# A change to a kernel

A Trainium2 kernel in Tile for eight cores. Each change is traced through the code before it is run; then its result is given, and at the end why.

## The inputs

From the reference program:

~~~python
kernel_name = 'mk_seq_preln_d1_jaxref_r8_046dd5'
~~~

The reference program's inputs, by name, type and shape, before any split over the cores:

~~~text
L0_attn_hidden_states: bfloat16 [8, 512, 256]
L0_attn_q_w: bfloat16 [2048, 256]
L0_attn_q_b: bfloat16 [2048]
L0_attn_k_w: bfloat16 [2048, 256]
L0_attn_k_b: bfloat16 [2048]
L0_attn_v_w: bfloat16 [2048, 256]
L0_attn_v_b: bfloat16 [2048]
L0_attn_a_w: bfloat16 [16, 256]
L0_attn_a_b: bfloat16 [16]
L0_attn_b_w: bfloat16 [16, 256]
L0_attn_b_b: bfloat16 [16]
L0_attn_og_w: bfloat16 [2048, 256]
L0_attn_o_w: bfloat16 [256, 2048]
L0_attn_o_b: bfloat16 [256]
L0_ffn_w_fc: bfloat16 [640, 256]
L0_ffn_w_proj: bfloat16 [256, 640]
~~~

## The kernel

This version passes the check below.

~~~python
import concourse.bass as bass
import concourse.tile as tile
from concourse import mybir
from concourse.masks import make_identity
F32 = mybir.dt.float32
BF16 = mybir.dt.bfloat16
AF = mybir.ActivationFunctionType
ALU = mybir.AluOpType
NH, D, H, L = 16, 128, 256, 512
NT = L // 128
HF = 640
NF = HF // 128
BLOCKS = [(0, 1), (2,), (3,)]
NB = len(BLOCKS)
LN_EPS = 1e-5
NORM_EPS2 = float(D) * 1e-24
def input_shard_spec():
    return {"L0_attn_hidden_states": (("core_a", "core_b", "hbm"), None, None)}
def kernel(tc, ins, outs):
    nc = tc.nc
    x_d = ins["L0_attn_hidden_states"][0]
    out_d = outs[0]
    import contextlib
    with contextlib.ExitStack() as es:
        cst = es.enter_context(tc.sbuf_pool(name="cst", bufs=1))
        wk = es.enter_context(tc.sbuf_pool(name="wk", bufs=4))
        ps = es.enter_context(tc.psum_pool(name="ps", bufs=4))
        dr = es.enter_context(tc.tile_pool(name="dr", bufs=1, space=bass.MemoryType.DRAM))
        def mm(shape, dtype=F32, name="mm"):
            return ps.tile(shape, dtype, tag="mm", name=name)
        def opb(c, shape, name="op"):
            return ps.tile(shape, F32, tag=f"op{c}", name=name, bufs=1)
        ET = mybir.EngineType
        es.enter_context(tc.manual_schedule(engines={ET.PE, ET.Activation, ET.DVE, ET.Pool, ET.SP}))
        xt = cst.tile([128, NT, H], BF16, name="xt")
        xv = x_d.rearrange("(t p) f -> p t f", p=128)
        nc.sync.dma_start(out=xt[:, 0:2, :], in_=xv[:, 0:2, :])
        nc.scalar.dma_start(out=xt[:, 2:4, :], in_=xv[:, 2:4, :])
        qkb_row = cst.tile([32, D], BF16, name="qkb_row")
        nc.scalar.dma_start(out=qkb_row[0:16, :], in_=ins["L0_attn_q_b"][:].rearrange("(h d) -> h d", d=D))
        nc.scalar.dma_start(out=qkb_row[16:32, :], in_=ins["L0_attn_k_b"][:].rearrange("(h d) -> h d", d=D))
        wT = {}
        for nm in ("q", "k", "v", "og"):
            wT[nm] = cst.tile([128, 2, NH * D], BF16, name=f"w{nm}T")
        bwT = cst.tile([128, 2, NH], BF16, name="bwT")
        owT = cst.tile([128, NH, H], BF16, name="owT")
        fcT = cst.tile([128, 2, HF], BF16, name="fcT")
        pjT = cst.tile([128, NF, H], BF16, name="pjT")
        vb = cst.tile([128, NH * D], BF16, name="vb")
        ob = cst.tile([128, H], BF16, name="ob")
        bb = cst.tile([128, NH], BF16, name="bb")
        def wload(nm, g):
            sl = slice(g * 512, (g + 1) * 512)
            nc.sync.dma_start_transpose(out=wT[nm][:, :, sl], in_=ins[f"L0_attn_{nm}_w"][sl, :])
        def owload(g):
            nc.sync.dma_start_transpose(out=owT[:, g * 4:(g + 1) * 4, :],
                                        in_=ins["L0_attn_o_w"][:, g * 512:(g + 1) * 512])
        def wrest(nm):
            dst, src = {"fc": (fcT, "L0_ffn_w_fc"), "pj": (pjT, "L0_ffn_w_proj"),
                        "bw": (bwT, "L0_attn_b_w")}[nm]
            nc.sync.dma_start_transpose(out=dst[:], in_=ins[src][:, :])
        wload("q", 0)
        wload("k", 0)
        wrest("bw")
        nc.sync.dma_start(out=bb[:], in_=ins["L0_attn_b_b"][:].partition_broadcast(128))
        for g in range(1, 4):
            wload("q", g)
            wload("k", g)
        wload("v", 0)
        wload("og", 0)
        nc.sync.dma_start(out=vb[:], in_=ins["L0_attn_v_b"][:].partition_broadcast(128))
        nc.sync.dma_start(out=ob[:], in_=ins["L0_attn_o_b"][:].partition_broadcast(128))
        wrest("fc")
        wrest("pj")
        wload("og", 1)
        wload("v", 1)
        owload(0)
        owload(1)
        late = [lambda: (wload("og", 2), wload("v", 2), owload(2)),
                lambda: (wload("og", 3), wload("v", 3), owload(3)), lambda: None, lambda: None]
        wz = cst.tile([128, 512], BF16, name="wz")
        nc.vector.memset(wz[:], 0.0)
        eps_t = cst.tile([128, 1], F32, name="eps_t")
        nc.vector.memset(eps_t[:], LN_EPS)
        ones_c = cst.tile([128, 1], BF16, name="ones_c")
        nc.vector.memset(ones_c[:], 1.0)
        ones_f = cst.tile([128, 128], F32, name="ones_f")
        nc.gpsimd.memset(ones_f[:], 1.0)
        ptz = [cst.tile([128, 8, 128], BF16, name=f"pt{i}") for i in range(2)]
        for one in ptz:
            nc.gpsimd.memset(one[:], 0.0)
        dummy = cst.tile([128, 1], F32, name="dummy")
        nc.scalar.activation(dummy[:], eps_t[:], AF.Sqrt)
        ident = cst.tile([128, 128], BF16, name="ident")
        make_identity(nc, ident[:])
        mask = cst.tile([128, 64], BF16, name="mask")
        nc.gpsimd.memset(mask[:], 1.0)
        for c in range(2):
            half = mask[c * 64:(c + 1) * 64, :]
            nc.gpsimd.affine_select(out=half, in_=half, compare_op=ALU.is_ge, fill=0.0, base=0,
                                    pattern=[[1, 64]], channel_multiplier=-1)
        def warm(n, cols=512):
            wps = mm([128, 512], name="warm")
            for _ in range(n):
                nc.tensor.matmul(wps[:, 0:cols], lhsT=wz[:, 0:128], rhs=wz[:, 0:cols], start=True, stop=True)
        warm(10)
        I32 = mybir.dt.int32
        def rsqrt_steps(eng, w, y, n, nm):
            ti = wk.tile([128, n], I32, name=f"nt{nm}", bufs=2)
            a = wk.tile([128, n], F32, name=f"na{nm}", bufs=2)
            eng.tensor_scalar(ti[:], w.bitcast(I32), 1, None, ALU.arith_shift_right)
            yield
            eng.tensor_scalar(y.bitcast(I32), ti[:], -1.0, 1597463007.0, ALU.mult, ALU.add)
            yield
            for _ in range(2):
                eng.tensor_tensor(a[:], y, y, ALU.mult)
                yield
                eng.scalar_tensor_tensor(a[:], a[:], -0.5, w, ALU.mult, ALU.mult)
                yield
                eng.scalar_tensor_tensor(y, a[:], 1.5, y, ALU.add, ALU.mult)
                yield
        def normalize(eng, dst, src, mean, rs):
            if eng == "act":
                nb = wk.tile([128, 1], F32, name="nb")
                nc.vector.scalar_tensor_tensor(nb[:], mean, -1.0, rs, ALU.mult, ALU.mult)
                nc.scalar.activation(dst, src, AF.Identity, scale=rs, bias=nb[:])
            else:
                eng.tensor_scalar(dst, src, mean, rs, ALU.subtract, ALU.mult)
        hsT = cst.tile([128, 2, L], BF16, name="hsT")
        mv1 = cst.tile([128, NT, 2], F32, name="mv1")
        rs1 = cst.tile([128, NT], F32, name="rs1")
        st1 = wk.tile([128, NT, 6], F32, name="st1", bufs=1)
        def stats(*ts):
            for t in ts:
                nc.vector.bn_stats(out=st1[:, t, :], in_=xt[:, t, :])
        def aggr(*ts):
            for t in ts:
                nc.vector.bn_aggr(out=mv1[:, t, :], in_=st1[:, t, :])
        def std(half):
            hl = slice(2 * half, 2 * half + 2)
            nc.scalar.activation(rs1[:, hl], mv1[:, hl, 1], AF.Sqrt, bias=eps_t[:])
        def rstd(half):
            hl = slice(2 * half, 2 * half + 2)
            nc.vector.reciprocal(rs1[:, hl], rs1[:, hl])
        def norm_T(t, copy):
            hs = wk.tile([128, H], BF16, name="hs1")
            normalize(nc.vector, hs[:], xt[:, t, :], mv1[:, t, 0:1], rs1[:, t:t + 1])
            tp = mm([128, 2, 128], BF16, name="tp1")
            for kb in range(2):
                nc.tensor.transpose(tp[:, kb, :], hs[:, kb * 128:(kb + 1) * 128], ident[:])
            copy(hsT[:, :, t * 128:(t + 1) * 128], tp[:])
        stats(0, 1)
        aggr(0, 1)
        std(0)
        stats(2, 3)
        rstd(0)
        aggr(2, 3)
        std(1)
        norm_T(0, nc.scalar.copy)
        warm(1, 256)
        norm_T(1, nc.scalar.copy)
        rstd(1)
        warm(1, 256)
        norm_T(2, nc.scalar.copy)
        norm_T(3, nc.vector.tensor_copy)
        bps = opb(0, [128, 512], name="bps")[:].bitcast(BF16)[:, 0:32]
        nc.tensor.transpose(bps, qkb_row[:], ident[0:32, 0:32])
        qkb = cst.tile([128, 32], F32, name="qkb")
        nc.vector.tensor_copy(qkb[:], bps)
        side = []
        def pull(n, big=False):
            for _ in range(n):
                ready = [one for one in side if one[1] == 0 or (big and one[1] < 0)]
                for one in side:
                    if one[1] > 0:
                        one[1] -= 1
                for one in sorted(ready, key=lambda one: (one[2], one[3] == turn[0])):
                    try:
                        if one[1] < 0:
                            big = False
                        one[1] = next(one[0]) or 0
                        turn[0] += 1
                        one[3] = turn[0]
                        break
                    except StopIteration:
                        side.remove(one)
        turn = [1]
        def add(gen, rank=1):
            side.append([gen, 0, rank, 0])
        qT = cst.tile([128, NH, L], BF16, name="qT")
        kT = cst.tile([128, NH, L], BF16, name="kT")
        ssq = {}
        rn = cst.tile([128, 4, 2, 4, NT], F32, name="rn")
        rqd = dr.tile([64, 128], BF16, name="rqd")
        rqbc = cst.tile([128, NH, L], BF16, name="rqbc")
        sqs = {}
        K_ON_DVE = (0, 1, 2, 3, 5, 8, 11, 14)
        Q_SQ_DVE = (4, 7, 9, 12, 14, 15)
        def qk_proj(h):
            pp = []
            for j in range(2):
                p = (opb(j, [128, L], name="qk") if h % 3 == 2 else mm([128, L], name="qk"))[:]
                pp.append(p)
            w = L // 2 if h == 0 else L
            for c in range(0, L, w):
                for j, nm in enumerate("qk"):
                    for kb in range(2):
                        nc.tensor.matmul(pp[j][:, c:c + w], lhsT=wT[nm][:, kb, h * D:(h + 1) * D],
                                         rhs=hsT[:, kb, c:c + w], start=kb == 0, stop=kb == 1,
                                         skip_group_check=True)
            for j, dst in enumerate((qT, kT)):
                p = pp[j]
                bias = qkb[:, j * 16 + h:j * 16 + h + 1]
                if j == 1 and h in K_ON_DVE:
                    nc.vector.tensor_scalar(dst[:, h, :], p, bias, None, ALU.add)
                    pull(1)
                else:
                    nc.scalar.activation(dst[:, h, :], p, AF.Identity, bias=bias)
        xob = cst.tile([128, NT, H], BF16, name="xob")
        def qk_sq(h):
            for j in (1, 0):
                dst = (qT, kT)[j]
                sq = wk.tile([128, L], BF16, name=f"sq{j}")
                eng = nc.gpsimd if j == 0 and h not in Q_SQ_DVE else nc.vector
                eng.tensor_tensor(sq[:], dst[:, h, :], dst[:, h, :], ALU.mult)
                if eng is nc.vector:
                    pull(1)
                sqs[h, j] = sq
        def qk_sums(h):
            if h % 4 == 0:
                ssq[h // 4] = ps.tile([128, 2, 4, NT], F32, name="ssq", tag="y", bufs=2)
            for j in (1, 0):
                sq = sqs.pop((h, j))
                for t in range(NT):
                    nc.tensor.matmul(ssq[h // 4][:, j, h % 4, t:t + 1], lhsT=sq[:, t * 128:(t + 1) * 128],
                                     rhs=ones_c[:], start=True, stop=True)
        bz = cst.tile([128, NT, NH], F32, name="bz")
        beta = cst.tile([128, NH, NT], F32, name="beta")
        rkb = cst.tile([128, NH, NT], F32, name="rkb")
        def norm_begin(g):
            w = wk.tile([128, 32], F32, name="nw", bufs=2)
            nc.vector.tensor_scalar(w[:], ssq[g][:].rearrange("p a h t -> p (a h t)"), NORM_EPS2, None,
                                    ALU.max)
            return w
        def norm_steps(g, w):
            y = rn[:, g, :, :, :].rearrange("p a h t -> p (a h t)")
            yield from rsqrt_steps(nc.vector, w[:], y, 32, "n")
            rqb = wk.tile([128, 16], BF16, name="rqb", bufs=2)
            nc.vector.tensor_copy(rqb[:], rn[:, g, 0, :, :].rearrange("p h t -> p (h t)"))
            nc.vector.tensor_tensor(rkb[:, g * 4:(g + 1) * 4, :], rn[:, g, 1, :, :],
                                    beta[:, g * 4:(g + 1) * 4, :], ALU.mult)
            yield 6
            rqp = mm([16, 128], BF16, name="rqp")
            nc.tensor.transpose(rqp[:], rqb[:], ident[:])
            yield 2
            rqs = wk.tile([16, 128], BF16, name="rqs", bufs=2)
            nc.vector.tensor_copy(rqs[:], rqp[:])
            nc.sync.dma_start(out=rqd[g * 16:(g + 1) * 16, :], in_=rqs[:])
            src = rqd[g * 16:(g + 1) * 16, :].rearrange("a b -> (a b)")
            nc.sync.dma_start(out=rqbc[:, g * 4:(g + 1) * 4, :].rearrange("p h l -> p (h l)"),
                              in_=src.partition_broadcast(128))
            late.pop(0)()
            yield
        def beta_logits():
            bp = mm([128, NT, NH], name="bp")
            for t in range(NT):
                for kb in range(2):
                    nc.tensor.matmul(bp[:, t, :], lhsT=hsT[:, kb, t * 128:(t + 1) * 128], rhs=bwT[:, kb, :],
                                     start=kb == 0, stop=kb == 1)
            nc.vector.tensor_tensor(bz[:], bp[:], bb[:].unsqueeze(1).to_broadcast([128, NT, NH]), ALU.add)
        def betas():
            nc.scalar.activation(beta[:].rearrange("p h t -> p t h"), bz[:], AF.Softplus)
        tern = {}
        fsc = cst.tile([128, 1], F32, name="fsc")
        def tern_steps(w, nm, nap):
            wf = w[:].rearrange("p a b -> p (a b)")
            n = wf.shape[1]
            C = n // 5
            lo = cst.tile([128, n], BF16, name=f"lo{nm}")
            I16 = mybir.dt.int16
            nc.vector.tensor_scalar(lo[:].bitcast(I16), wf.bitcast(I16), 0x7FFF, None, ALU.bitwise_and)
            yield nap
            p = mm([128, 1], name=f"abp{nm}")
            for c in range(n // 128):
                nc.tensor.matmul(p[:], lhsT=lo[:, c * 128:(c + 1) * 128], rhs=ones_c[:], start=c == 0,
                                 stop=c == n // 128 - 1)
            yield 1
            s = cst.tile([128, 1], F32, name=f"abs{nm}")
            nc.vector.tensor_copy(s[:], p[:])
            yield nap
            p = mm([128, 1], name=f"abt{nm}")
            nc.tensor.matmul(p[:], lhsT=ones_f[:], rhs=s[:], start=True, stop=True)
            yield 1
            m = cst.tile([128, 1], F32, name=f"mean{nm}")
            nc.vector.tensor_scalar(m[:], p[:], 1.0 / (n * 128), 1e-5, ALU.mult, ALU.max)
            yield
            th = cst.tile([128, 2], F32, name=f"th{nm}")
            nc.vector.tensor_scalar(th[:, 0:1], m[:], 0.7, None, ALU.mult)
            nc.vector.tensor_scalar(th[:, 1:2], m[:], -0.7, None, ALU.mult)
            yield -1
            nc.vector.tensor_scalar(lo[:], wf, th[:, 1:2], None, ALU.is_lt)
            yield -1
            nc.vector.tensor_scalar(wf, wf, th[:, 0:1], None, ALU.is_gt)
            yield
            for c in range(5):
                cs = slice(c * C, (c + 1) * C)
                nc.gpsimd.tensor_tensor(wf[:, cs], wf[:, cs], lo[:, cs], ALU.subtract)
                yield
            tern[nm] = m
        def tern_all():
            yield from tern_steps(fcT, "fc", 3)
            yield from tern_steps(pjT, "pj", 6)
            nc.vector.tensor_tensor(fsc[:], tern["fc"][:], tern["fc"][:], ALU.mult)
            nc.vector.tensor_tensor(fsc[:], fsc[:], tern["pj"][:], ALU.mult)
            yield
        x1 = cst.tile([128, NT, H], F32, name="x1")
        fin = cst.tile([128, NT, H], BF16, name="fin")
        hs2T = cst.tile([128, 2, L], BF16, name="hs2T")
        items = []
        for b, tl in enumerate(BLOCKS):
            n = 8 // len(tl)
            items += [(b, list(range(h, h + n)), tl) for h in range(0, NH, n)]
        nj = len(items)
        vs, scs, pts, grs, ops, gos, ys = {}, {}, {}, {}, {}, {}, {}
        def v_piece(J, i):
            b, hl, tl = items[J]
            t = tl[i % len(tl)]
            h0 = hl[0] if len(tl) == 2 else hl[4 * i]
            p = opb(i, [128, 512], name="v")
            for kb in range(2):
                nc.tensor.matmul(p[:], lhsT=hsT[:, kb, t * 128:(t + 1) * 128],
                                 rhs=wT["v"][:, kb, h0 * D:h0 * D + 512], start=kb == 0, stop=kb == 1)
            v = wk.tile([128, 512], BF16, name="v_sb", bufs=4)
            nc.vector.tensor_tensor(v[:], p[:], vb[:, h0 * D:h0 * D + 512], ALU.add)
            for hh in range(4):
                vs[J, h0 + hh, t] = v[:, hh * D:(hh + 1) * D]
        def pairs(J):
            b, hl, tl = items[J]
            return [(h, t) for h in hl for t in tl]
        def stage_s(J):
            sp = mm([128, 8, 64], name="S")
            for n, (h, t) in enumerate(pairs(J)):
                for c in range(2):
                    tk = slice(t * 128 + c * 64, t * 128 + c * 64 + 64)
                    nc.tensor.matmul(sp[c * 64:(c + 1) * 64, n, :], lhsT=kT[:, h, tk], rhs=qT[:, h, tk],
                                     start=True, stop=True, skip_group_check=True)
            scs[J] = sp, wk.tile([128, 8, 64], BF16, name="sc", bufs=2)
        def stage_sc(J, pr):
            sp, sc = scs[J]
            for n, (h, t) in list(enumerate(pairs(J)))[pr * 4:pr * 4 + 4]:
                nc.scalar.activation(sc[:, n, :], sp[:, n, :], AF.Copy, scale=rkb[:, h, t:t + 1])
        def stage_pt(J):
            sc = scs.pop(J)[1]
            for c in range(2):
                cs = slice(c * 64, (c + 1) * 64)
                eng = nc.vector
                eng.tensor_tensor(ptz[J % 2][cs, :, cs], sc[cs, :, :],
                                  mask[cs, :].unsqueeze(1).to_broadcast([64, 8, 64]), ALU.mult)
        def stage_pv(J):
            op = [opb(c, [128, 4, 128]) for c in range(2)]
            for n, (h, t) in enumerate(pairs(J)):
                nc.tensor.matmul(op[n // 4][:, n % 4, :], lhsT=vs[J, h, t], rhs=ptz[J % 2][:, n, :], start=True,
                                 stop=True)
            ops[J] = op
        def stage_og(J, pr):
            b, hl, tl = items[J]
            hl = hl[pr * len(hl) // 2:(pr + 1) * len(hl) // 2]
            tok = slice(tl[0] * 128, (tl[-1] + 1) * 128)
            N = len(tl) * 128
            p = mm([128, len(hl), N], name="og")
            for n, h in enumerate(hl):
                for kb in range(2):
                    nc.tensor.matmul(p[:, n, :], lhsT=wT["og"][:, kb, h * D:(h + 1) * D], rhs=hsT[:, kb, tok],
                                     start=kb == 0, stop=kb == 1)
            gs = wk.tile([128, len(hl), N], BF16, name=f"gs{len(tl)}", bufs=3)
            nc.scalar.activation(gs[:], p[:], AF.Silu)
            if pr == 0:
                grs[J] = wk.tile([128, 8, 128], BF16, name="gr", bufs=3)
            gr = grs[J][:, pr * 4:pr * 4 + 4, :].rearrange("p n i -> p (n i)")
            nc.gpsimd.tensor_tensor(gr.rearrange("p (h l) -> p h l", l=N), gs[:], rqbc[:, hl[0]:hl[-1] + 1, tok],
                                    ALU.mult)
        def stage_go(J, half):
            if half == 0:
                gos[J] = wk.tile([128, 8, 128], BF16, name="go", bufs=2)
            sl = slice(half * 4, half * 4 + 4)
            nc.vector.tensor_tensor(gos[J][:, sl, :], ops[J][half][:], grs[J][:, sl, :], ALU.mult)
        def stage_y(J, half):
            b, hl, tl = items[J]
            go = gos[J]
            if b not in ys:
                ys[b] = ps.tile([128, len(tl), H], F32, name="y", tag="y", bufs=2)
                for i, t in enumerate(tl):
                    nc.tensor.matmul(ys[b][:, i, :], lhsT=ident[:], rhs=xob[:, t, :], start=i == 0, stop=False,
                                     skip_group_check=True)
            for n, (h, t) in list(enumerate(pairs(J)))[half * 4:half * 4 + 4]:
                nc.tensor.matmul(ys[b][:, tl.index(t), :], lhsT=go[:, n, :],
                                 rhs=owT[:, h, :], start=False, stop=h == NH - 1, skip_group_check=True)
        every = [cst.tile([128, nt, 8, H], BF16, name=f"every{b}")
                 for b, nt in enumerate(map(len, BLOCKS))]
        def send(b, i):
            t = BLOCKS[b][i]
            parts = [(0, 128, t)] if b < NB - 1 else [(32 * k, 32 * k + 32, t + k) for k in range(4)]
            for lo, hi, s in parts:
                cc.remote_dma_broadcast_einops(every[b][lo:hi, i, :, :], fin[lo:hi, t, :], remote_sem=cc.sems[s],
                                               repeat="R p f -> S p R f")
            for lo, hi, s in parts:
                cc.wait_inc(cc.sems[s], 16, acquire=[every[b][lo:hi, i, :, :]])
                nc.sync.dma_start(out=out_d[:, t * 128 + lo:t * 128 + hi, :].rearrange("r p f -> p r f"),
                                  in_=every[b][lo:hi, i, :, :])
        ff = {}
        def ffn_ln(b, i):
            nt = len(BLOCKS[b])
            if i == 0:
                ff[b] = dict(mv=wk.tile([128, nt, 2], F32, name="mv2", bufs=2), hs={}, tp={},
                             sc=wk.tile([128, nt], F32, name="sc2", bufs=2),
                             f=wk.tile([128, NF, nt * 128], BF16, name=f"f{nt}", bufs=1), steps=ffn_sc(b))
            st = wk.tile([128, 6], F32, name="st2", bufs=2)
            nc.vector.bn_stats(out=st[:], in_=ys[b][:, i, :])
            nc.vector.bn_aggr(out=ff[b]["mv"][:, i, :], in_=st[:])
        def ffn_hs(b, i, eng):
            hs = wk.tile([128, H], BF16, name="hs2")
            mean = ff[b]["mv"][:, i, 0:1]
            if eng == "act":
                nb = wk.tile([128, 1], F32, name="nb")
                nc.vector.tensor_scalar(nb[:], mean, -1.0, None, ALU.mult)
                nc.scalar.activation(hs[:], ys[b][:, i, :], AF.Identity, bias=nb[:])
            else:
                eng.tensor_scalar(hs[:], ys[b][:, i, :], mean, None, ALU.subtract)
            ff[b]["hs"][i] = hs
        def ffn_sc(b):
            sc = ff[b]["sc"][:]
            nc.vector.tensor_scalar(sc, ff[b]["mv"][:, :, 1], LN_EPS, None, ALU.add)
            yield
            nc.vector.reciprocal(sc, sc)
            yield
            nc.vector.tensor_scalar(sc, sc, fsc[:], None, ALU.mult)
            while True:
                yield
        def ffn_tp(b, i):
            tp = mm([128, 2, 128], BF16, name="tp2")
            for kb in range(2):
                nc.tensor.transpose(tp[:, kb, :], ff[b]["hs"][i][:, kb * 128:(kb + 1) * 128], ident[:])
            ff[b]["tp"][i] = tp
        def ffn_tc(b, i, copy):
            t = BLOCKS[b][i]
            copy(hs2T[:, :, t * 128:(t + 1) * 128], ff[b]["tp"][i][:])
        def ffn_x1(b, i):
            nc.scalar.copy(x1[:, BLOCKS[b][i], :], ys[b][:, i, :])
        def ffn_fc(b, *cs, on_pool=(), relu_dve=()):
            N = len(BLOCKS[b]) * 128
            c0 = BLOCKS[b][0] * 128
            rs = []
            for c in cs:
                fp = mm([128, N], name="fc")
                for kb in range(2):
                    nc.tensor.matmul(fp[:], lhsT=fcT[:, kb, c * 128:(c + 1) * 128],
                                     rhs=hs2T[:, kb, c0:c0 + N], start=kb == 0, stop=kb == 1)
                r = wk.tile([128, N], BF16, name=f"r{N}", bufs=5)
                if c in relu_dve:
                    nc.vector.tensor_scalar(r[:], fp[:], 0.0, None, ALU.max)
                else:
                    nc.scalar.activation(r[:], fp[:], AF.Relu)
                if relu_dve:
                    rs.append((c, r))
                    continue
                eng = nc.gpsimd if c in on_pool else nc.vector
                eng.tensor_tensor(ff[b]["f"][:, c, :], r[:], r[:], ALU.mult)
                if eng is nc.vector:
                    next(ff[b]["steps"])
            for c, r in rs:
                nc.vector.tensor_tensor(ff[b]["f"][:, c, :], r[:], r[:], ALU.mult)
        def ffn_pj(b, i):
            t = BLOCKS[b][i]
            pp = mm([128, H], name="pj")
            for c in range(NF):
                nc.tensor.matmul(pp[:], lhsT=ff[b]["f"][:, c, i * 128:(i + 1) * 128], rhs=pjT[:, c, :],
                                 start=c == 0, stop=c == NF - 1)
            nc.vector.scalar_tensor_tensor(fin[:, t, :], pp[:], ff[b]["sc"][:, i:i + 1], x1[:, t, :], ALU.mult, ALU.add)
            send(b, i)
        DV, AC = nc.vector.tensor_copy, nc.scalar.copy
        plan = {
            (4, 0): lambda: (ffn_ln(0, 0), ffn_ln(0, 1), ffn_hs(0, 0, "act"), ffn_hs(0, 1, "act")),
            (4, 6): lambda: (ffn_tp(0, 0), ffn_tp(0, 1), ffn_tc(0, 0, DV)),
            (4, 8): lambda: (ffn_tc(0, 1, AC), ffn_x1(0, 0), ffn_x1(0, 1)),
            (4, 7): lambda: ffn_fc(0, 0),
            (5, 1): lambda: ffn_fc(0, 1),
            (5, 2): lambda: ffn_fc(0, 2),
            (5, 3): lambda: ffn_fc(0, 3),
            (5, 4): lambda: ffn_fc(0, 4),
            (5, 0): lambda: pull(20) or pull(20, big=True) or pull(20, big=True) or pull(20),
            (5, 7): lambda: ffn_pj(0, 0),
            (6, 1): lambda: (ffn_ln(1, 0), ffn_hs(1, 0, "act"), next(ff[1]["steps"]), ffn_pj(0, 1)),
            (6, 4): lambda: next(ff[1]["steps"]),
            (6, 6): lambda: (ffn_tp(1, 0), ffn_tc(1, 0, AC), ffn_x1(1, 0)),
            (6, 8): lambda: ffn_fc(1, 0, 1, 2, on_pool=(0, 2)),
            (6, 7): lambda: ffn_fc(1, 3, 4),
            (7, 1): lambda: ffn_pj(1, 0),
        }
        for h in range(NH + 2):
            if h == NH + 1:
                stage_og(1, 1)
            if h < NH:
                qk_proj(h)
            if 1 <= h <= NH:
                qk_sq(h - 1)
            if h >= 2:
                qk_sums(h - 2)
                if (h - 2) % 4 == 3:
                    add(norm_steps((h - 2) // 4, norm_begin((h - 2) // 4)), 0)
            if h == 2:
                beta_logits()
            if h == 4:
                betas()
            if h == 8:
                nc.scalar.activation(dummy[:], eps_t[:], AF.Silu)
                add(tern_all())
            if 8 <= h < 8 + NT:
                nc.gpsimd.tensor_tensor(xob[:, h - 8, :], xt[:, h - 8, :], ob[:], ALU.add)
            if h == NH - 4:
                v_piece(0, 0)
            if h == NH - 3:
                v_piece(0, 1)
            if h == NH - 2:
                stage_og(0, 0)
            if h == NH - 1:
                stage_s(0)
                stage_sc(0, 0)
                stage_sc(0, 1)
                stage_og(0, 1)
            if h == NH:
                stage_pt(0)
                stage_og(1, 0)
            pull(2, big=True)
        for J in range(nj):
            b = items[J][0]
            more = J + 1 < nj
            ahead = J + 2 < nj
            def slot(k, n):
                plan.get((J, k), lambda: None)()
                pull(n, big=k == 1)
            if more:
                stage_s(J + 1)
                stage_sc(J + 1, 0)
            slot(0, 0)
            stage_pv(J)
            stage_go(J, 0)
            stage_go(J, 1)
            slot(1, 5)
            if ahead:
                stage_og(J + 2, 0)
            if more:
                stage_sc(J + 1, 1)
            slot(2, 0)
            if ahead:
                stage_og(J + 2, 1)
            slot(3, 1)
            if more:
                v_piece(J + 1, 0)
                slot(4, 0)
                stage_pt(J + 1)
                slot(5, 3)
                stage_y(J, 0)
                slot(6, 0)
                v_piece(J + 1, 1)
                slot(8, 3)
            else:
                stage_y(J, 0)
            stage_y(J, 1)
            slot(7, 3)
            if J == 3:
                assert not late and "fc" in tern
                cc = es.enter_context(tc.collective(replica_groups=[list(range(8))],
                                                    shared_outs=[e[:] for e in every], sems=NT + 3))
        b = NB - 1
        ffn_ln(b, 0)
        ffn_hs(b, 0, nc.vector)
        ffn_x1(b, 0)
        warm(2)
        for kb, copy in enumerate((DV, AC)):
            tp = mm([128, 128], BF16, name="tp3")
            nc.tensor.transpose(tp[:], ff[b]["hs"][0][:, kb * 128:(kb + 1) * 128], ident[:])
            copy(hs2T[:, kb, L - 128:], tp[:])
        for _ in range(3):
            next(ff[b]["steps"])
        ffn_fc(b, *range(NF), relu_dve=(1,))
        ffn_pj(b, 0)
~~~

## The check

Each version is built for the chip and then run in the instruction-level simulator with its race detector on. The run must end, and the outputs must be finite and agree with the reference within bounds. A version can fail by a data race, a semaphore race, a deadlock, NaN or inf, wrong values, a read of memory that it has not written, or a refusal by the build. The simulator fills memory that was never written with NaN and refuses most reads of bytes that still belong to an earlier tile. Tile gives a tile its slot at its first write; tiles of one tag take their slots in the order in which the code first writes them, while other ready work may be reordered; a deadlock over slots is found when the kernel is built. The race detector takes semaphore waits and drains, with what follows from them, as order. Queue order serves between TensorE's matmuls and transposes, except in the row-tile case below; on another engine it does not order a compute instruction's write after an earlier compute instruction's read, whatever the distance. It also counts as data races, when nothing orders them, two engines on one PSUM bank and 32-partition quadrant, reads included; two matmuls from different row tiles of one tiling mode into one bank and quadrant; and two Pool instructions in which different Q7 cores both read or both write the same 16 partitions, the cores being counted from each operand's start partition. A wait on an engine's compute instruction covers its earlier compute instructions. Most reads of SBUF or PSUM bytes last written under another tensor's name are refused, padding included.

## Change 1, to the kernel above

~~~diff
--- before.py
+++ after.py
@@ -491,9 +491,8 @@
             (5, 7): lambda: ffn_pj(0, 0),
             (6, 1): lambda: (ffn_ln(1, 0), ffn_hs(1, 0, "act"), next(ff[1]["steps"]), ffn_pj(0, 1)),
             (6, 4): lambda: next(ff[1]["steps"]),
-            (6, 6): lambda: (ffn_tp(1, 0), ffn_tc(1, 0, AC), ffn_x1(1, 0)),
-            (6, 8): lambda: ffn_fc(1, 0, 1, 2, on_pool=(0, 2)),
-            (6, 7): lambda: ffn_fc(1, 3, 4),
+            (6, 8): lambda: (ffn_tp(1, 0), ffn_tc(1, 0, AC), ffn_x1(1, 0)),
+            (6, 7): lambda: ffn_fc(1, *range(NF), on_pool=(0, 2)),
             (7, 1): lambda: ffn_pj(1, 0),
         }
         for h in range(NH + 2):
@@ -503,10 +502,12 @@
                 qk_proj(h)
             if 1 <= h <= NH:
                 qk_sq(h - 1)
-            if h >= 2:
-                qk_sums(h - 2)
-                if (h - 2) % 4 == 3:
-                    add(norm_steps((h - 2) // 4, norm_begin((h - 2) // 4)), 0)
+            for hh in {2: (), 13: (10, 11)}.get(h, (h - 3,) if h < 13 else (h - 2,)):
+                if hh < 0:
+                    continue
+                qk_sums(hh)
+                if hh % 4 == 3:
+                    add(norm_steps(hh // 4, norm_begin(hh // 4)), 0)
             if h == 2:
                 beta_logits()
             if h == 4:
~~~

### Trace

1. The hunks, in order.
 - Plan hunk: block 1's `ffn_tp`/`ffn_tc`/`ffn_x1` move from (6, 6) to (6, 8). `ffn_fc(1, 0, 1, 2)` and `ffn_fc(1, 3, 4)` become one call at (6, 7). Touched: tags `mm`, `y`, `r128`, `f1`; `hs2T`, `x1`; generator `ff[1]["steps"]`.
 - Sums hunk: `qk_sums` runs one iteration later up to h = 12, then two at h = 13. Touched: tags `sq0`, `sq1`, `y` (`ssq`), and the start of the `norm_steps` generators. Through `pull`, that also moves `rqp`, `rqbc`, `rkb`, `late` and the ternary steps.

2. Coverage of the new loop. h = 0, 1 give -3, -2 and are skipped; h = 2 gives nothing; h = 3 gives 0; h = 12 gives 9; h = 13 gives 10 and 11; h = 14..17 give 12..15. Each head is summed once, and `sqs.pop` finds every key, since the head's `qk_sq` runs in an earlier iteration (head 11 at h = 12).

3. Are there enough `sq` slots? The pool has `bufs=4`. When head h-1 is squared, heads h-3 and h-2 still wait, so three are live. At h = 13 they are 10, 11 and 12. Three fit in four slots.

4. `ssq` uses tag `y`, `bufs=2`. First writes come at h = 3, 7, 11, 14. `norm_begin` reads them at h = 6, 10, 13, 17. The third needs the first, read at h = 6; the fourth needs the second, read at h = 10; `ys[0]` needs the third, read at h = 13. Every release precedes the reuse. Each sum is a single `start=True, stop=True` matmul, so the bank-wide clearing of has_written bits loses nothing.

5. Do the shifted norms still write before their readers? Pulls are numbered from the end of h = 6. By `K_ON_DVE`, `Q_SQ_DVE` and the final `pull(2, big=True)`:
 - h6: 1-2; h7: 3-5; h8: 6-10; h9: 11-13; h10: 14-17; h11: 18-21; h12: 22-24.
 - h13: 25-28; h14: 29-32; h15: 33-36; h16: 37-40; h17: 41-42; J = 0 slot 1: 43-47.
 A norm generator has eight rsqrt resumes. The ninth writes `rqb` and `rkb` and yields 6, the tenth transposes `rqp` and yields 2, the eleventh copies, sends the DMAs and pops `late`.

6. Group 0: resumes 1-9 at pulls 1-9, the tenth at 16, the eleventh at 19 (h = 11). `betas()` was emitted at h = 4, before the `rkb` product at pull 9. The first reader of `rqbc` is `stage_og(0, 0)` at h = 14, so this closes.

7. Group 1 is added at h = 10, before pull 16. Pull 16 goes to group 0, 17-18 to group 1, 19 to group 0, 20-26 to group 1 resumes 3-9. Group 2 is added before pull 27 and takes 27-32. Pull 33 is group 1's tenth, 34-35 are group 2's seventh and eighth, 36 is group 1's eleventh, 37 is group 2's ninth. Group 1's `rqbc` is thus emitted in the last pull of h = 15, and `stage_og(1, 0)` reads heads 4-5 at h = 16. It is in time by one pull.

8. Group 2 cools over 38-43. Group 3 is added at h = 17 and takes 41-43. Pull 44 is group 2's tenth, 45-46 are group 3's, 47 is group 2's eleventh. `stage_og(2, 0)` follows `slot(1, 5)`, whose last pull is 47. Again written just before the read. Group 3 reaches its ninth at 51 and its eleventh at 61, inside slot 1 of J = 1 (58-62), before `stage_og(3, 0)`. `stage_sc(3, 0)` at J = 2 finds `rkb`. `late` empties by 61; og/v/o parts 2 are loaded at 19, parts 3 at 36, ahead of their readers.

9. The ternary generator ranks below the norms. Its first step takes pull 10 (yield 3) and its second pull 14, which writes `abpfc`, an `mm` tile. It cools until 15, but pulls 16-37 all belong to norms. The copy `nc.vector.tensor_copy(s[:], p[:])` comes only at pull 38, in h = 16. Does one of four `mm` slots held from h = 10 to h = 16 make a cycle?

10. Later `mm` writes in that span: `rqp` (pull 16), q/k of 12, q/k of 13, `og` at h = 14, q/k of 15, `rqp` (pull 33), `S`, `og` at h = 15. Heads 11 and 14 use `opb`. Three slots remain.
 - Each q/k pair is read inside its own `qk_proj`. The first `rqp` is read at 19, before head 12.
 - The tightest place is h = 15: `abp`, `rqp`, `S` and `og` are four at once, exactly four slots. q/k of 15 were already read by the scalar engine. The next `mm` write is `stage_og(1, 0)` at h = 16, after both 36 and 38.
 So no write needs a fifth slot if a new tile may take any freed slot. Allocation comes from a free pool, with release after a tile's accessors. Under a strict rotation q of 13 would wait on `abp`, and the vector copy would sit behind squares that depend on q of 13: a deadlock. The free pool closes it, though that margin is thin.

11. Does ternary work finish? The third step is at 38, the `abt` matmul at 52, its read at 54, the thresholds at 55. The first big step falls at pull 59 (J = 1), the second in slot 1 of J = 2, followed by five Pool subtractions in J = 2. `tern["fc"]` is set in slot 5 of J = 2, so the assertion at J = 3 holds, and `fcT` is ready for (4, 7). The pj half starts there: its sum matmul in slot 7 of J = 2, its copy in slot 1 of J = 3, `abt` in slot 5, thresholds in slot 8. One big step follows in J = 4, and the big pulls of (5, 0) complete the rest and write `fsc`. The third `ffn_sc` step reads `fsc` at (5, 2), and `pjT` is first read at (5, 7). Both are in time. Neither pj PSUM tile crosses four `mm` writes.

12. Small norm tiles with `bufs=2`: at most two groups overlap. Group 3's `nw` at h = 17 reuses group 1's, last needed by about pull 25. `rqb` and `rqs` likewise are consumed before the third group.

13. Plan move. `hs2` of block 1 is written at (6, 1), transposed at (6, 8), copied into `hs2T`, and `ffn_fc` follows at (6, 7), which runs after slot 8. `ys[1]` is read later by `ffn_x1`, but `ys[2]` at `stage_y(6, 0)` can use the slot of `ys[0]`, last read at (4, 8). No further `y` tile follows.

14. The merged `ffn_fc` keeps `on_pool=(0, 2)`, so c = 1, 3, 4 advance `steps` three times, as the two calls did. After (6, 1) and (6, 4) the first of these does the `fsc` product, before `ffn_pj(1, 0)` at (7, 1). Five `r128` tiles have five buffers; each `fc` PSUM tile is read by its own relu at once. Pool squares read SBUF `r` only. `f1` is rewritten for block 2 after `ffn_pj(1, 0)`.

15. Weighing. Every moved read follows its writer in code order, the two tightest by a single pull, and Tile's dependencies supply the waits. The riskiest access is the ternary `abpfc` tile held across h = 10 to 16; four `mm` slots cover the peak at h = 15 under free-pool allocation. The forecast is a pass, with a slot deadlock as the main alternative.

Verdict before the run: it passes the check (chance of passing: 70 in 100).

### Result

The version passed the check.

## Why change 1 passed

A near version read memory that it had not written, or went out of bounds:

~~~text
concourse.bass_interp.WorkerFailure: Worker process crashed during simulation: 1 (exit code 1), 2 (exit code 1), 3 (exit code 1), 4 (exit code 1), 5 (exit code 1), 6 (exit code 1), 7 (exit code 1), 8 (exit code 1)
Worker 1 raised RuntimeError: Attempt to read data for sbuf tensor rqbc_230 (id: 40) accessed memory that's uninitialized
(The other workers' errors are in this exception's `raised`, and on stderr.)
~~~

From that version to this one:

~~~diff
--- before.py
+++ after.py
@@ -503,5 +503,5 @@
             if 1 <= h <= NH:
                 qk_sq(h - 1)
-            for hh in {2: (), 14: (11, 12)}.get(h, (h - 3,) if h < 14 else (h - 2,)):
+            for hh in {2: (), 13: (10, 11)}.get(h, (h - 3,) if h < 13 else (h - 2,)):
                 if hh < 0:
                     continue
~~~

The rule, from the code and the simulator's uninitialized-read message: `norm_steps` must emit group g's write of `rqbc` before `stage_og` reads those heads. `pull` decides when.

The tight place is group 2. With `13: (10, 11)` it is added in h = 13 before pull 27. It takes pulls 27-32, 34 and 35, and its ninth resume is 37. The line `yield 6` puts the tenth at 44 and `yield 2` the eleventh at 47. That is the last pull of `slot(1, 5)` at J = 0. `stage_og(J + 2, 0)` follows at once and reads heads 8-9. No pull is spare.

With `14: (11, 12)`, head 11 is summed at h = 14, so group 2 joins before pull 31. It then alternates with group 1 and, from h = 17, group 3. Its ninth resume is 42, its tenth 49, its eleventh 52, in slot 8. `stage_og(2, 0)` already stands after pull 47, so it reads bytes of `rqbc` that nothing has written. That matches the message, which names `rqbc_230`; the heads are not named, and 8-9 come from this count.

The merged `ffn_fc` also holds: with c = 1, 3, 4 on the vector engine, `steps` still reaches the `fsc` product before `ffn_pj(1, 0)`.

On a chip. No chip run of this version is shown, and a pass in the simulator leaves that open.

The trace in hindsight. The forecast was right. Step 8 decided it: group 2's eleventh resume at pull 47, "written just before the read". The near version's failure confirms that this was the place at risk, although step 15 ranked the `abpfc` tile as riskier.

Step 7 is false in "It is in time by one pull": group 1 writes at pull 36, and `qk_sq(15)` makes pulls 37 and 38 before `stage_og(1, 0)`, so two pulls are spare. Step 15 repeats it in "the two tightest by a single pull": group 1 has two spare, group 2 none.

Step 10 rested on slots being taken from a free pool. The pass settles that this build found no slot deadlock.

To carry over. When a change delays a generator that a pull counter interleaves with others, recount each group's last resume, cooldowns and alternation included, against the line that first reads its output, and note how many pulls are spare.
